# A change to a kernel

A Trainium2 kernel in raw Bass. Each change is traced through the code before it is run; then its result is given, and at the end why.

## The inputs

From the reference program:

~~~python
kernel_name = 'mk_decoder_preln_d1_seqx_r8_9339b6'
~~~

The reference program's inputs, by name, type and shape:

~~~text
x: float32 [16, 256, 128]
ctx_768: float32 [16, 1601, 96]
L0_attn_w_q: float32 [128, 128]
L0_attn_b_q: float32 [128]
L0_attn_w_k: float32 [128, 128]
L0_attn_b_k: float32 [128]
L0_attn_w_v: float32 [128, 128]
L0_attn_b_v: float32 [128]
L0_attn_w_out: float32 [128, 128]
L0_attn_b_out: float32 [128]
L0_xattn_Wq: float32 [128, 1024]
L0_xattn_Wk: float32 [96, 1024]
L0_xattn_Wv: float32 [96, 1024]
L0_xattn_Wo: float32 [1024, 128]
L0_xattn_bo: float32 [128]
L0_ffn_attention_mask: float32 [4, 1, 512, 512]
L0_ffn_position_ids: int32 [4, 512]
L0_ffn_router_w: float32 [128, 1]
L0_ffn_router_b: float32 [1]
L0_ffn_wq: float32 [128, 128]
L0_ffn_wk: float32 [128, 128]
L0_ffn_wv: float32 [128, 128]
L0_ffn_wo: float32 [128, 128]
L0_ffn_w1: float32 [128, 512]
L0_ffn_w2: float32 [512, 128]
L0_ffn_ln1: float32 [128]
L0_ffn_ln2: float32 [128]
~~~

## The kernel

This version passes the check below. Parts that the changes do not touch are left out, as marked.

~~~python
from collections import namedtuple
from contextlib import ExitStack
import numpy as np
import concourse.bass as bass
from concourse import mybir
F32 = mybir.dt.float32
BF16 = mybir.dt.bfloat16
F16 = mybir.dt.float16
I32 = mybir.dt.int32
ALU = mybir.AluOpType
ACT = mybir.ActivationFunctionType
AX_X = mybir.AxisListType.X
AX_XY = mybir.AxisListType.XY
P = 128
B, S, D = 16, 256, 128
T = S // P
NC, DC = 1601, 96
H, DH = 16, 64
KT = 13
KP = -(-NC // KT)
KFULL = NC - (KP - 1) * KT
HP = H // 2
QD = 4
MC = H * DC // P
QC = MC // QD
W2 = 2 * S
TILES = HP * KT
TOTAL = B * TILES
F = 512
FH, FD = 16, 8
CAP = S // 8
NSEL = CAP - 1
MB, MS = 4, 512
NG = B // 4
LN_EPS, RMS_EPS = 1e-5, 1e-6
ROPE_BASE = 10000.0
PRING = 10
ERING = 12
AV_LAG = 8
ROUND_LAG = 2
LO_LAG = 4
NQ = 4
NKEY = KT * KP // NQ
EARLY = 4
SA_SCALE = float(D) ** -0.5
TURN = (6.28125, 0.00193500518798828125, 3.0199159819560e-07)
MAGIC = 1.5 * 2.0 ** 23
REST = 2.0 ** -6
KEEP = 1.0 - REST
SHIFT = 6
EXPONENT = 0x7F800000
SHIFT_ROW = 4096.0
LEAST = -3.0e38
PI = 3.1415925
Step = namedtuple("Step", "kind a i")
def self_attention(b):
    return [(k, b) for k in ("ln_stats0", "ln0", "sa_t", "sa_qk", "sa_v", "sa_s", "sa_turn", "sa_o",
                             "ln_stats1", "sa_n2", "sa_f")]
def chosen(gq):
    kinds = ((1, "c_gather"), (0, "c_rs1"), (0, "c_ra1"), (1, "c_turn"), (1, "c_qkm"), (0, "c_rope"), (1, "c_val"),
             (1, "c_tqk"), (0, "c_keys"), (1, "c_sc"), (1, "c_texp"), (0, "c_den"), (1, "c_att"), (1, "c_tatt"),
             (1, "c_po"), (0, "c_rs2"), (0, "c_ra2"), (1, "c_thid"), (1, "c_up"), (1, "c_down"))
    return [(u, (k, gq)) for u, k in kinds] + [(1, ("c_scat", gq, b4)) for b4 in range(4)]
SA_PLACES = (4, 6, 8, 10, 30, 32, 56)
SEL_PLACE = 34
TURN_PLACES = (58, 60, 62, 64)
SIGMA_PLACE = 71
CHOSEN_PLACES = (82, 84, 86, 88, 90, 97)
Q_LEAD, MAX_LEAD, ROW_LEAD = 38, 35, 9
def beside_plan():
    at = {}
    for gq in range(NG - 1):
        places = iter([TILES * b + k for b in range(4 * gq + 4, 4 * gq + 8) for k in CHOSEN_PLACES])
        n = 0
        for uses_bank, step in chosen(gq):
            n = next(p for p in places if p > n) if uses_bank else n + 1
            at.setdefault(n // TILES, []).append((n % TILES, step))
    return at
def transposes_of(b):
    return [("ctx_t", b, part, t0, min(t0 + 7, KT)) for part in range(2) for t0 in (0, 7)]
def context_of(b):
    return [(k, b, x) for k in ("ctx_hi", "ctx_lo") for x in range(2)]
def spread(steps, first, last):
    return [(first + k * (last - first + 1) // len(steps), step) for k, step in enumerate(steps)]
def ahead(n):
    todo = [(KT * hp - Q_LEAD, ("q", n, hp)) for hp in range(HP)]
    for h in range(0, H, EARLY):
        first = KT * h // 2
        start = 1 if n == 0 and h == EARLY else first - MAX_LEAD
        for k, ht in spread(range(T * h, T * h + T * EARLY), start, first - ROW_LEAD - 3):
            todo += [(k, ("diff", n, ht)), (k + 1, ("base", n, ht)), (k + 2, ("fold", n, ht))]
        todo += [(first - ROW_LEAD, ("placemax", n, h, h + EARLY))]
    return todo
# ... lines 94 to 97 left out
        after = AV_LAG + KT + 5
# ... lines 99 to 164 left out
SPARE = {
# ... lines 166 to 173 left out
    def __init__(self, eng):
        self.eng, self.seen = eng, {}
    def wait_ge(self, sem, value):
        if self.seen.get(id(sem), 0) < value:
            self.eng.wait_ge(sem, value)
            self.seen[id(sem)] = value
def build(nc, a, out):
    with ExitStack() as ctx:
        def sb(name, shape, dt=F32, until=ctx):
            return until.enter_context(nc.sbuf_tensor(name, shape, dt))
        sems = {}
        def sg(name):
            if name not in sems:
                sems[name] = ctx.enter_context(nc.semaphore(name))
            return sems[name]
        pe, act, dve, pool, sp = nc.tensor, nc.scalar, nc.vector, nc.gpsimd, nc.sync
        PS = ctx.enter_context(nc.psum_tensor("PS", [P, 8, 512], F32))
# ... lines 191 to 216 left out
        X = sb("X", [P, B * T, D])
        XW = D + 1 + FD
        X3 = sb("X3", [P, 4, T, XW])
        GT = sb("GT", [P, 4, T, CAP])
# ... lines 221 to 232 left out
        XS = sb("XS", [P, XW])
# ... lines 234 to 240 left out
        QK = sb("QK", [P, 2, FH, 2, FD // 2])
        QR = sb("QR", [P, 2, FH, 2, FD // 2])
        rt = sb("rt", [P, 2, 2 * FH, FD // 2])
        fqkT = sb("fqkT", [P, 2, P])
        VX = sb("VX", [P, 4, FH // 4, 32])
        KX = sb("KX", [P, 4, FH, CAP])
        SC = sb("SC", [P, FH, CAP])
        fmx = sb("fmx", [P, FH])
        fden = sb("fden", [P, FH])
        ON = sb("ON", [P, FH, FD])
        oT = sb("oT", [P, P])
        XA = sb("XA", [P, D])
# ... lines 253 to 255 left out
        HT = spread_keys[:, 0, :].rearrange("p (f n) -> p f n", n=P)
        eT = spread_keys[:, 1, :].rearrange("p (h q) -> p h q", q=P)
        hn4 = spread_keys[:, 2, :].rearrange("p (b r k) -> p b r k", b=4, r=4)
        GS = spread_keys[:, 3, 0:T * P].rearrange("p (t q) -> p t q", q=P)
        X2T = sb("X2T", [P, 2, 2, S], BF16)
        G = sb("G", [P, 2, H, DC], BF16)
        M = sb("M", [P, MC, D])
        rden_u = sb("rden_u", [P, 2, 4])
        Cf = sb("Cf", [KP, KT, DC])
        Ch = [sb(f"Ch{i}", [KP, KT, DC + 1], F16) for i in range(2)]
        Cl = [sb(f"Cl{i}", [KP, KT, DC + 1], F16) for i in range(2)]
        ChT = [sb(f"ChT{i}", [DC + 1, KT, KP], F16) for i in range(2)]
        ClT = [sb(f"ClT{i}", [DC, KT, KP], F16) for i in range(2)]
        AH = sb("AH", [DC + 1, H * S], F16)
        AL = sb("AL", [DC, H * S], F16)
        KD = [sb(f"KD{i}", [DC, 2 * NKEY], F16) for i in range(2)]
        over = sb("over", [P, 2, 2, NKEY])
        cmx = sb("cmx", [KP, 1])
        top = sb("top", [P, 4])
        sigma = sb("sigma", [P, 4])
        u_scale = sb("u_scale", [P, 4])
        U = [sb(f"U{i}", [P, 4, DC + 1]) for i in range(2)]
        Un = [sb(f"Un{i}", [P, T, 4, DC]) for i in range(2)]
        UT = sb("UT", [P, T, QC, P])
        pmax = sb("pmax", [P, 2, H * T])
        mh = sb("mh", [H * T, P], F16)
        xn = sb("xn", [P, T, D])
        xT = sb("xT", [P, S])
        qT = sb("qT", [P, S])
        kT = sb("kT", [P, S])
        vp = sb("vp", [P, T, D])
        nm = sb("nm", [P, T])
        den = sb("den", [P, T])
        rden = sb("rden", [P, T])
        ex = sb("ex", [P, T, S])
        exT = sb("exT", [P, T, T, P])
        xn2 = sb("xn2", [P, T, D])
        raw = ctx.enter_context(ExitStack())
        wv, woutT, brow = (sb(n, [P, P], until=raw) for n in ("wv", "woutT", "brow"))
        big = {n: sb(n, [P, HP, D if n in ("xWqT", "xWo") else DC], until=raw)
               for n in ("xWqT", "xWkT", "xWo")}
        wvd = sb("wvd", [P, HP, 320], until=raw)
        raw.close()
        PF = sb("PF", [KP, PRING, W2])
        EH = sb("EH", [KP, ERING, W2], F16)
        EL = sb("EL", [KP, ERING, W2], F16)
        x_dram = a["x"].rearrange("b (p t) d -> p b t d", t=T)
        out_dram = out.rearrange("b (p t) d -> p b t d", t=T)
        X4 = X[:, :, :].rearrange("p (b t) d -> p b t d", t=T)
        rows = [slice(32 * b4, 32 * b4 + 32) for b4 in range(4)]
        GM_BANKS = ((2, 3, 4, 5), (0, 1, 6, 4))
        G2 = G[:, :, :, :].rearrange("p w (j e) c -> p w e j c", e=2)
        M_CHUNKS = [of for m in range(HP // 2)
                    for of in (((2 * m, 0),), ((2 * m, P), (2 * m + 1, -64)), ((2 * m + 1, 64),))]
        CONST_IDENT, CONST_HALF, CONST_ALL = 4, 5, 28
        HALVES = (slice(0, 7), slice(7, KT))
        order = whole_order()
        at = {(s.kind, *s.a): s.i for s in order}
        spare = [s for s in order if s.kind in SPARE]
        spare_place = {(s.kind, *s.a): k for k, s in enumerate(spare)}
        tail_from = spare_place["c_gather", NG - 1]
        M_PLACED = {}
        for s in order:
            if s.kind == "placemax":
                for hp in range(s.a[1] // 2, s.a[2] // 2):
                    M_PLACED[s.a[0], hp] = 16 * s.i
        def rounded(p):
            return (sg("eh_act"), p // 4 + 1) if p % 4 == 0 else (sg("eh_dve"), p // 4 * 3 + p % 4)
        def lowered(p):
            return (sg("lo_dve"), p // 4 + 1) if p % 4 == 0 else (sg("lo_pool"), p // 4 * 3 + p % 4)
        def bank_of(s):
            k = spare_place[(s.kind, *s.a)] - tail_from
            return 7 if k < 0 else k % 8
        def left(s):
            return sg(SPARE[s.kind]), s.i * (T if s.kind == "sel_row" else 1)
        def freed(s):
            k = spare_place[(s.kind, *s.a)]
            before = k - 1 if k < tail_from else k - 8
            if before < 0 or tail_from <= k < tail_from + 8:
                return None
            return left(spare[before])
        fold_of = {s.a: s.i for s in order if s.kind == "fold"}
        def tensor_program():
            w = Waits(pe)
            def bank_free(s):
                k = spare_place[(s.kind, *s.a)]
                if tail_from <= k < tail_from + 8:
                    w.wait_ge(*left(spare[tail_from - 1]))
                    w.wait_ge(sg("u"), B * HP)
                    w.wait_ge(sg("relu"), len(fold_of))
                    w.wait_ge(sg("fold"), len(fold_of))
                    w.wait_ge(sg("ex"), TOTAL)
                elif freed(s):
                    w.wait_ge(*freed(s))
                return bank_of(s)
            for s in order:
                k, i = s.kind, s.i
                if k == "st":
                    n, = s.a
                    b, hp, t = n // TILES, n % TILES // KT, n % KT
                    j, kb = b % 2, n % 2
                    cs = slice(hp * W2, (hp + 1) * W2)
                    w.wait_ge(sg("in_negmax"), M_PLACED[b, hp])
                    w.wait_ge(sg("q_lo"), at["q", b, hp])
                    w.wait_ge(sg("ct"), 4 * (b + 1))
                    if n >= 2:
                        w.wait_ge(sg("ex"), n - 1)
                    else:
                        w.wait_ge(sg("m_done"), 4)
                    w.wait_ge(sg("const"), CONST_ALL)
                    o = PS[0:KP, 4 + kb, :]
                    pe.matmul(o, ChT[j][:, t, :], AH[:, cs], start=True, stop=False)
                    pe.matmul(o, ClT[j][:, t, :], AL[:, cs], start=False, stop=True).then_inc(sg("st"), 1)
                elif k == "av":
                    n, = s.a
                    b, hp, t = n // TILES, n % TILES // KT, n % KT
                    j, r = b % 2, n % ERING
                    kr = KP if t < KFULL else KP - 1
                    w.wait_ge(*rounded(n // 2))
                    w.wait_ge(*lowered(n // 2))
                    w.wait_ge(sg("c_split"), 2 * (b + 1))
                    w.wait_ge(sg("const"), CONST_ALL)
                    if t == 0 and n > 0:
                        w.wait_ge(sg("u"), b * HP + hp)
                    for q in range(4):
                        qs, u0 = slice(q * P, (q + 1) * P), q * (DC + 1)
                        pe.matmul(PS[:, 6, u0:u0 + DC + 1], EH[0:kr, r, qs], Ch[j][0:kr, t, :],
                                  start=(t == 0 and q == 0), stop=False, skip_group_check=True)
                        m = pe.matmul(PS[:, 6, u0:u0 + DC + 1], EL[0:kr, r, qs], Cl[j][0:kr, t, :], start=False,
                                      stop=(t == KT - 1), skip_group_check=True)
                    m.then_inc(sg("av"), 1)
                elif k in ("diff", "base"):
                    b, ht = s.a
                    j, bank = b % 2, 2 if k == "diff" else 0
                    w.wait_ge(sg("keys"), b + 1)
                    w.wait_ge(sg("q_hi"), at["q", b, ht // 4])
                    if i > 1:
                        w.wait_ge(sg("relu" if k == "diff" else "fold"), i - 1)
                    else:
                        w.wait_ge(sg("g_lo"), 4)
                    src = KD[j][:, :] if k == "diff" else ChT[j][0:DC, :, :].rearrange("p t k -> p (t k)")
                    for n in range(2):
                        m = pe.matmul(PS[:, bank + n, 0:NKEY], AH[0:DC, ht * P:(ht + 1) * P],
# ... lines 399 to 429 left out
                elif k == "ctx_t":
# ... lines 431 to 436 left out
                    for t in range(t0, t1):
                        m = pe.transpose(bank[:, (t - t0) * KP:(t - t0 + 1) * KP], src[:, t, 0:DC], identb[0:KP, 0:KP])
                    m.then_inc(sg("ct_mm"), 1)
                elif k == "placemax":
# ... lines 441 to 445 left out
                elif k == "sigma":
                    w.wait_ge(sg("cmx"), i)
                    bank_free(s)
                    pe.transpose(PS[:, 7, 0:KP], cmx[:, :].to_broadcast([KP, P]),
                                 ident[0:KP, 0:KP]).then_inc(sg("sg_mm"), 1)
                elif k == "sa_t":
                    w.wait_ge(sg("xn"), i)
# ... lines 453 to 639 left out
        def scalar_program():
            w = Waits(act)
            for s in order:
                k, i = s.kind, s.i
                if k == "st":
                    n, = s.a
                    w.wait_ge(sg("st"), n + 1)
                    if n >= PRING:
                        w.wait_ge(*lowered((n - PRING) // 2))
                    act.activation(PF[:, n % PRING, :], PS[0:KP, 4 + n % 2, :], ACT.Exp).then_inc(sg("ex"), 1)
                elif k == "round" and s.a[0] % 4 == 0:
                    n = 2 * s.a[0] + 1
                    f, r = n % PRING, n % ERING
                    w.wait_ge(sg("ex"), n + 1)
                    if n >= ERING:
                        w.wait_ge(sg("av"), n - ERING + 1)
                    act.activation(EH[:, r - 1:r + 1, :], PF[:, f - 1:f + 1, :], ACT.Copy,
                                   scale=KEEP).then_inc(sg("eh_act"), 1)
                elif k == "av":
                    n, = s.a
                    if n % KT == KT - 1:
                        x = n // KT
                        w.wait_ge(sg("av"), n + 1)
                        if x >= 2:
                            w.wait_ge(sg("un"), x - 1)
# ... lines 665 to 677 left out
                elif k == "q":
# ... lines 679 to 682 left out
                    act.activation(AH[0:DC, hp * W2:(hp + 1) * W2], PS[0:DC, 7, :], ACT.Copy,
                                   scale=KEEP).then_inc(sg("q_hi"), 1)
                elif k == "ctx_t":
                    b, part, t0, t1 = s.a
# ... lines 687 to 689 left out
                    act.activation((ChT, ClT)[part][b % 2][0:DC, t0:t1, :],
                                   PS[0:DC, 7, :].bitcast(F16)[:, 0:(t1 - t0) * KP].rearrange(
                                       "p (t k) -> p t k", k=KP), ACT.Copy).then_inc(sg("ct"), 1)
                elif k == "placemax":
                    b, h0, h1 = s.a
# ... lines 695 to 697 left out
                    act.activation(mh[0:n, :], PS[0:n, 7, 0:P], ACT.Copy,
                                   scale=-1.0 / (KEEP * SHIFT_ROW)).then_inc(sg("pm_hi"), 1)
                elif k == "ctx_scale":
                    b, = s.a
                    w.wait_ge(sg("sigma"), b + 1)
                    act.activation(Cf[:, :, :], Cf[:, :, :], ACT.Copy,
                                   scale=sigma[0:KP, b % 4:b % 4 + 1]).then_inc(sg("c_scaled"), 1)
                elif k == "ctx_hi":
                    b, x = s.a
                    w.wait_ge(sg("c_scaled"), b + 1)
                    if b >= 2:
                        w.wait_ge(sg("av"), (b - 1) * TILES)
                        w.wait_ge(sg("ct_mm"), 4 * (b - 1))
                    act.activation(Ch[b % 2][:, HALVES[x], 0:DC], Cf[:, HALVES[x], :], ACT.Copy,
# ... lines 712 to 726 left out
                elif k == "sa_s":
# ... lines 728 to 730 left out
                    for t in range(T):
                        m = act.activation(ex[:, t, :], PS[:, 7, t * S:(t + 1) * S], ACT.Exp,
                                           bias=nm[:, t:t + 1], accum_out=den[:, t:t + 1])
                    m.then_inc(sg("sa_ex"), 1)
                elif k == "sa_turn":
# ... lines 736 to 739 left out
                elif k == "sa_f":
# ... lines 741 to 743 left out
                    act.activation(X2T[:, 0, b % 2, :], PS[:, 7, 0:S], ACT.Copy,
                                   scale=u_scale[:, b % 4:b % 4 + 1]).then_inc(sg("x2_hi"), 1)
                elif k == "gm" and s.a[1] < 2:
                    q, even = s.a
                    w.wait_ge(sg("g_mm"), 2 * q + even + 1)
# ... lines 749 to 759 left out
                    w.wait_ge(sg("ctn_mm"), i)
                    act.activation(hnT[:, :], PS[:, bank_of(s), 0:P], ACT.Copy).then_inc(sg("c_hnT"), 1)
                elif k == "c_qkm":
                    w.wait_ge(sg("cq_mm"), i)
                    w.wait_ge(sg("c_msel"), i)
                    act.activation(QK[:, :, :, :, :].rearrange("p w h u f -> p (w h u f)"),
                                   PS[:, bank_of(s), S:2 * S], ACT.Copy).then_inc(sg("c_qk"), 1)
                elif k == "c_tqk":
                    w.wait_ge(sg("ctq_mm"), i)
                    act.activation(fqkT[:, :, :], PS[:, bank_of(s), 0:2 * P].rearrange("p (w q) -> p w q", q=P),
                                   ACT.Copy).then_inc(sg("c_fqk"), 1)
                elif k == "c_sc":
                    w.wait_ge(sg("c_scs"), i)
                    act.activation(SC[:, :, 0:NSEL], SC[:, :, 0:NSEL], ACT.Exp).then_inc(sg("c_exp"), 1)
                elif k == "c_texp":
                    w.wait_ge(sg("cte_mm"), i)
                    act.activation(eT[:, :, :], PS[:, bank_of(s), :].rearrange("p (h q) -> p h q", q=P),
                                   ACT.Copy).then_inc(sg("c_eT"), 1)
                elif k == "c_tatt":
                    w.wait_ge(sg("cta_mm"), i)
                    act.activation(oT[:, :], PS[:, bank_of(s), 0:P], ACT.Copy).then_inc(sg("c_oT"), 1)
                elif k == "c_thid":
                    w.wait_ge(sg("cth_mm"), i)
                    act.activation(hn2T[:, :], PS[:, bank_of(s), 0:P], ACT.Copy).then_inc(sg("c_hn2T"), 1)
                elif k == "c_up":
                    w.wait_ge(sg("cu_mm"), i)
                    act.activation(HT[:, :, :], PS[:, bank_of(s), :].rearrange("p (f n) -> p f n", n=P),
                                   ACT.Gelu_apprx_tanh).then_inc(sg("c_ht"), 1)
        def vector_program():
            w = Waits(dve)
            dve.memset(wvd[:, :, :], 0.0).then_inc(sg("wvd_zero"), 1)
            def normalize(which, b, dst_of, done):
                w.wait_ge(sg(f"ln_rstd{which}"), b + 1)
                for t in range(T):
                    m = dve.tensor_scalar(dst_of(t), X[:, T * b + t, :], mv[:, which, t, 0:1],
                                          rstd[:, which, t:t + 1], ALU.subtract, ALU.mult)
                m.then_inc(sg(done), 1)
            for s in order:
                k, i = s.kind, s.i
                if k == "round" and s.a[0] % 4:
                    n = 2 * s.a[0] + 1
                    f, r = n % PRING, n % ERING
                    w.wait_ge(sg("ex"), n + 1)
                    if n >= ERING:
                        w.wait_ge(sg("av"), n - ERING + 1)
                    dve.tensor_scalar(EH[:, r - 1:r + 1, :], PF[:, f - 1:f + 1, :], KEEP, None,
                                      ALU.mult).then_inc(sg("eh_dve"), 1)
                elif k == "lo" and s.a[0] % 4 == 0:
                    n = 2 * s.a[0] + 1
                    f, r = n % PRING, n % ERING
                    w.wait_ge(sg("ex"), n + 1)
                    w.wait_ge(*rounded(n // 2))
                    if n >= ERING:
                        w.wait_ge(sg("av"), n - ERING + 1)
                    dve.tensor_tensor(EL[:, r - 1:r + 1, :], PF[:, f - 1:f + 1, :], EH[:, r - 1:r + 1, :],
                                      ALU.subtract).then_inc(sg("lo_dve"), 1)
                elif k == "keys":
                    b, = s.a
                    keys = ChT[b % 2][0:DC, :, :].rearrange("p t k -> p (t k)")
                    w.wait_ge(sg("ct"), 4 * b + 2)
                    if b >= 2:
                        w.wait_ge(sg("diff_mm"), fold_of[b - 2, T * H - 1])
                    dve.tensor_tensor(KD[b % 2][:, :], keys[:, 2 * NKEY:4 * NKEY], keys[:, 0:2 * NKEY],
                                      ALU.subtract).then_inc(sg("keys"), 1)
                elif k == "fold":
                    b, ht = s.a
                    w.wait_ge(sg("relu"), i)
                    w.wait_ge(sg("base_mm"), i)
                    o = over[:, i % 2, :, :]
                    dve.tensor_tensor_reduce(out=o, in0=o, in1=PS[:, 0:2, 0:NKEY], scale=1.0, scalar=LEAST, op0=ALU.add,
                                             op1=ALU.max, accum_out=pmax[:, b % 2, ht:ht + 1]).then_inc(sg("fold"), 1)
                elif k == "q":
                    b, hp = s.a
                    cs = slice(hp * W2, (hp + 1) * W2)
                    w.wait_ge(sg("q_hi"), i)
                    if b >= 1:
                        w.wait_ge(sg("st"), (b - 1) * TILES + (hp + 1) * KT)
                    dve.tensor_tensor(AL[:, cs], PS[0:DC, 7, :], AH[0:DC, cs],
                                      ALU.subtract).then_inc(sg("q_lo"), 1)
                elif k == "norm":
                    x, = s.a
                    w.wait_ge(sg("u"), x + 1)
                    if x >= 2:
                        w.wait_ge(sg("un"), x - 1)
                    dve.reciprocal(rden_u[:, x % 2, :], U[x % 2][:, :, DC]).then_inc(sg("u_r"), 1)
                elif k == "proj":
                    b, qd = s.a
                    w.wait_ge(sg("pj_mm"), i)
                    w.wait_ge(sg("bo_added"), b + 1)
                    w.wait_ge(sg("pj_x"), i - 1)
                    dve.tensor_tensor(X[:, T * b:T * b + T, :], PS[:, 7, 0:T * D].rearrange("p (t d) -> p t d", d=D),
                                      X[:, T * b:T * b + T, :], ALU.add).then_inc(sg("pj_x"), 1)
                elif k == "ctx_max":
                    b, = s.a
                    w.wait_ge(sg("in_ctx"), 48 * (b + 1))
                    w.wait_ge(sg("sg_mm"), b)
                    dve.tensor_reduce(cmx[:, :], Cf[:, :, :], AX_XY, ALU.max, apply_absolute_value=True).then_inc(sg("cmx"), 1)
                elif k == "sigma":
                    b, = s.a
                    j = b % 4
                    e, inverse = top[:, j:j + 1], sigma[:, j:j + 1]
                    w.wait_ge(sg("sg_mm"), i)
                    dve.tensor_reduce(e, PS[:, 7, 0:KP], AX_X, ALU.max).then_inc(sg("sg_max"), 1)
                    w.wait_ge(sg("sg_max"), i)
                    dve.tensor_scalar(e, e, 2.0 ** -60, None, ALU.max).then_inc(sg("sg_step"), 1)
                    w.wait_ge(sg("sg_step"), 3 * i - 2)
                    dve.tensor_scalar(e.bitcast(I32), e.bitcast(I32), EXPONENT, None, ALU.bitwise_and).then_inc(sg("sg_step"), 1)
                    w.wait_ge(sg("sg_step"), 3 * i - 1)
                    dve.tensor_scalar(inverse.bitcast(I32), e.bitcast(I32), -1.0, float((254 + SHIFT + 6) << 23), ALU.mult,
                                      ALU.add).then_inc(sg("sg_step"), 1)
                    w.wait_ge(sg("sg_step"), 3 * i)
                    dve.tensor_scalar(u_scale[:, j:j + 1], top[:, j:j + 1], 2.0 ** -SHIFT, None,
                                      ALU.mult).then_inc(sg("sigma"), 1)
                elif k == "ctx_lo":
                    b, x = s.a
                    w.wait_ge(sg("c_hi"), 2 * b + x + 1)
                    if b >= 2:
                        w.wait_ge(sg("av"), (b - 1) * TILES)
                        w.wait_ge(sg("ct_mm"), 4 * (b - 1))
                    dve.scalar_tensor_tensor(out=Cl[b % 2][:, HALVES[x], 0:DC], in0=Ch[b % 2][:, HALVES[x], 0:DC],
                                             scalar=-KEEP / REST, in1=Cf[:, HALVES[x], :], op0=ALU.mult,
                                             op1=ALU.add).then_inc(sg("c_split"), 1)
                elif k in ("ln_stats0", "ln_stats1", "ln_stats2"):
                    b, which = s.a[0], int(k[-1])
                    if which == 0:
                        w.wait_ge(sg(f"in_x{min(b, 2)}"), 16 if b < 2 else 16 * (B - 2))
                        w.wait_ge(sg("xn"), i - 1)
                    elif which == 1:
                        w.wait_ge(sg("sa_x1"), i)
                        w.wait_ge(sg("xn2"), i - 1)
                    else:
                        w.wait_ge(sg("pj_x"), at["proj", b, QD - 1])
                        w.wait_ge(sg("x3"), i - 1)
# ... lines 893 to 903 left out
                elif k == "sa_qk":
                    w.wait_ge(sg("sa_qk_mm"), i)
                    w.wait_ge(sg("sa_s_mm"), i - 1)
                    dve.tensor_scalar(qT[:, :], PS[:, 7, 0:S], cols[:, 0:1], SA_SCALE, ALU.add,
                                      ALU.mult).then_inc(sg("sa_q"), 1)
                elif k == "sa_s":
# ... lines 910 to 913 left out
                elif k == "sa_o":
# ... lines 915 to 920 left out
                    for t in range(T):
                        m = dve.scalar_tensor_tensor(out=X[:, T * b + t, :], in0=PS[:, 7, t * P:(t + 1) * P],
                                                     scalar=rden[:, t:t + 1], in1=X[:, T * b + t, :],
                                                     op0=ALU.mult, op1=ALU.add)
                    m.then_inc(sg("sa_x1"), 1)
                elif k == "sa_n2":
# ... lines 927 to 929 left out
                elif k == "sa_f":
                    b, = s.a
                    w.wait_ge(sg("x2_hi"), i)
                    dve.scalar_tensor_tensor(out=X2T[:, 1, b % 2, :], in0=PS[:, 7, 0:S],
                                             scalar=u_scale[:, b % 4:b % 4 + 1],
                                             in1=X2T[:, 0, b % 2, :], op0=ALU.mult,
                                             op1=ALU.subtract).then_inc(sg("x2_lo"), 1)
                elif k == "wvo":
                    w.wait_ge(sg("wvo_mm"), 1)
                    w.wait_ge(sg("in_wvo"), 64)
                    dve.tensor_copy(wvo[:, :], PS[:, 7, 0:P])
                    dve.tensor_tensor(crow[:, :], PS[:, 7, P:2 * P], brow[:, :], ALU.add).then_inc(sg("crow"), 1)
                elif k == "gm":
                    q, part = s.a
                    even, bank = part % 2, GM_BANKS[q][part]
                    js = slice(4 * q, 4 * q + 4)
                    if part < 2:
                        w.wait_ge(sg("g_hi"), 2 * q + even + 1)
                        g = PS[:, bank, :].rearrange("p (h c) -> p h c", c=P)[:, :, 0:DC]
                        dve.scalar_tensor_tensor(out=G2[:, 1, even, js, :], in0=g, scalar=DH ** -0.5,
                                                 in1=G2[:, 0, even, js, :], op0=ALU.mult,
                                                 op1=ALU.subtract).then_inc(sg("g_lo"), 1)
                    else:
                        w.wait_ge(sg("m_mm"), 2 * q + even + 1)
                        c0 = (2 * q + even) * QC
                        dve.tensor_copy(M[:, c0:c0 + QC, :], PS[:, bank, 0:QC * P].rearrange(
                            "p (c d) -> p c d", d=P)).then_inc(sg("m_done"), 1)
                elif k == "trig":
# ... lines 958 to 967 left out
                    dve.tensor_scalar(turns[:, :, :], ang[:, :, :], float(1 / (2 * np.pi)), MAGIC, ALU.mult,
                                      ALU.add).then_inc(sg("trig_step"), 1)
                    w.wait_ge(sg("trig_step"), 3)
                    dve.tensor_scalar(turns[:, :, :], turns[:, :, :], -MAGIC, None, ALU.add).then_inc(sg("trig_step"), 1)
                    for j, part in enumerate(TURN):
                        w.wait_ge(sg("trig_step"), 4 + j)
                        dve.scalar_tensor_tensor(out=ang[:, :, :], in0=turns[:, :, :], scalar=-part, in1=ang[:, :, :],
                                                 op0=ALU.mult, op1=ALU.add).then_inc(sg("trig_step"), 1)
                    tr = trig[:, :, :, :, :].rearrange("p b t w f -> p (b t) w f")
                    w.wait_ge(sg("trig_step"), 7)
                    dve.tensor_scalar(tr[:, :, 0, :], ang[:, :, :], float(np.pi / 2), None,
                                      ALU.add).then_inc(sg("trig_step"), 1)
                    w.wait_ge(sg("trig_step"), 8)
                    dve.tensor_scalar(turns[:, :, :], tr[:, :, 0, :], PI, -2 * np.pi, ALU.is_gt,
                                      ALU.mult).then_inc(sg("trig_step"), 1)
                    w.wait_ge(sg("trig_step"), 9)
                    dve.tensor_tensor(tr[:, :, 0, :], tr[:, :, 0, :], turns[:, :, :], ALU.add).then_inc(sg("trig_step"), 1)
                    w.wait_ge(sg("trig_step"), 10)
                    dve.tensor_scalar(tr[:, :, 0, :], tr[:, :, 0, :], -PI, PI, ALU.max, ALU.min).then_inc(sg("trig_step"), 1)
                    dve.tensor_scalar(tr[:, :, 1, :], ang[:, :, :], -PI, PI, ALU.max, ALU.min).then_inc(sg("trig_step"), 1)
                elif k == "sel_w":
# ... lines 989 to 1004 left out
                    dve.tensor_scalar(X3[:, j, :, D], wraw[:, b % 2, :], rbc[:, 0:1], None,
                                      ALU.add).then_inc(sg("sel_w"), 1)
                elif k == "sel_count":
                    b, t = s.a
# ... lines 1009 to 1016 left out
                    dve.scalar_tensor_tensor(out=junk[:, 4 + t, :], in0=row, scalar=wt,
                                             in1=lower[:, t, :, :].rearrange("p u q -> p (u q)"), op0=ALU.is_equal,
                                             op1=ALU.mult, accum_out=cnt[:, j, 2, t:t + 1]).then_inc(sg("sel_cnt"), 1)
                elif k == "sel_rank":
                    b, = s.a
# ... lines 1022 to 1039 left out
                elif k in ("c_rs1", "c_rs2"):
                    n = int(k[-1])
                    x = XS[:, 0:D] if n == 1 else XA[:, :]
                    w.wait_ge(sg("cg_xs" if n == 1 else "c_xa"), i)
                    dve.tensor_tensor_reduce(out=sq[:, :], in0=x, in1=x, scale=1.0, scalar=0.0, op0=ALU.mult,
                                             op1=ALU.add, accum_out=ss[:, n - 1:n]).then_inc(sg(f"c_ss{n}"), 1)
                elif k in ("c_ra1", "c_ra2"):
                    n = int(k[-1])
# ... lines 1048 to 1060 left out
                elif k == "c_rope":
# ... lines 1062 to 1071 left out
                    w.wait_ge(sg("c_rt"), i)
                    dve.tensor_tensor(dst[:, :, 0, :], dst[:, :, 0, :], rt[:, 0, :, :], ALU.subtract)
                    dve.tensor_tensor(dst[:, :, 1, :], dst[:, :, 1, :], rt[:, 1, :, :], ALU.add).then_inc(sg("c_rope"), 1)
                elif k == "c_val":
                    w.wait_ge(sg("cv_mm"), i)
# ... lines 1077 to 1088 left out
                elif k == "c_sc":
                    w.wait_ge(sg("csc_mm"), i)
                    w.wait_ge(sg("const"), CONST_ALL)
                    dve.scalar_tensor_tensor(
# ... lines 1093 to 1095 left out
                        in1=msel[:, 0:NSEL].rearrange("p (o k) -> p o k", o=1).to_broadcast([P, FH, NSEL]),
                        op0=ALU.mult, op1=ALU.add).then_inc(sg("c_sc0"), 1)
                    w.wait_ge(sg("c_sc0"), i)
                    dve.tensor_reduce(fmx[:, :], SC[:, :, 0:NSEL], AX_X, ALU.max).then_inc(sg("c_fmx"), 1)
                    w.wait_ge(sg("c_fmx"), i)
                    dve.tensor_tensor(SC[:, :, 0:NSEL], SC[:, :, 0:NSEL],
                                      fmx[:, :].rearrange("p (h o) -> p h o", o=1).to_broadcast([P, FH, NSEL]),
                                      ALU.subtract).then_inc(sg("c_scs"), 1)
                elif k == "c_den":
                    w.wait_ge(sg("c_exp"), i)
                    dve.tensor_reduce(fden[:, :], SC[:, :, 0:NSEL], AX_X, ALU.add).then_inc(sg("c_d0"), 1)
                    w.wait_ge(sg("c_d0"), i)
                    dve.reciprocal(fden[:, :], fden[:, :]).then_inc(sg("c_den"), 1)
# ... lines 1109 to 1114 left out
                elif k == "c_po":
                    w.wait_ge(sg("cpo_mm"), i)
                    dve.tensor_tensor(XA[:, :], PS[:, bank_of(s), 0:D], XS[:, 0:D], ALU.add).then_inc(sg("c_xa"), 1)
                elif k == "c_thid":
                    w.wait_ge(sg("cth_mm"), i)
# ... lines 1120 to 1122 left out
                elif k == "c_down":
                    w.wait_ge(sg("cd_mm"), i)
                    dve.tensor_tensor(XA[:, :], PS[:, bank_of(s), 0:D], XA[:, :], ALU.add).then_inc(sg("c_x2"), 1)
                    w.wait_ge(sg("c_x2"), i)
                    dve.tensor_scalar(XA[:, :], XA[:, :], XS[:, D:D + 1], None, ALU.mult).then_inc(sg("c_proc"), 1)
                elif k == "c_scat":
                    gq, b4 = s.a
                    b = 4 * gq + b4
                    w.wait_ge(sg("cs_mm"), i)
                    dve.tensor_tensor(X[:, T * b:T * b + T, :], PS[:, bank_of(s), 0:T * D].rearrange(
                        "p (t d) -> p t d", d=D), X[:, T * b:T * b + T, :], ALU.add).then_inc(sg("c_out"), 1)
        def pool_program():
            w = Waits(pool)
            made = 0
            def const(ins):
                nonlocal made
                made += 1
                ins.then_inc(sg("const"), 1)
                w.wait_ge(sg("const"), made)
            def rsqrt(dst, var, n, scale, eps, eps_done, done, i):
                pool.tensor_scalar(dst, var, scale, eps, ALU.mult, ALU.add).then_inc(sg(eps_done), 1)
                w.wait_ge(sg(eps_done), i)
                pool.tensor_tensor(dst, dst, minus_half[:, 0:n], ALU.pow).then_inc(sg(done), 1)
            for t in (ident, identb):
                const(pool.memset(t[:, :], 0.0))
                const(pool.affine_select(out=t[:, :], in_=t[:, :], compare_op=ALU.not_equal, fill=1.0,
                                         base=0, pattern=[[-1, P]], channel_multiplier=1))
            assert made == CONST_IDENT
            const(pool.memset(minus_half[:, :], -0.5))
            assert made == CONST_HALF
            for s in order:
                k, i = s.kind, s.i
                if k == "consts":
                    const(pool.memset(lower[:, :, :, :], 1.0))
                    const(pool.memset(headmask[:, :], 1.0))
                    const(pool.memset(blockmask[:, :], 1.0))
                    for f in range(FD // 2):
                        inv = float(np.float32(1.0) / np.power(np.float32(ROPE_BASE), np.float32(2 * f / FD)))
                        const(pool.memset(inv_freq[:, f:f + 1], inv))
                    for t in range(T):
                        const(pool.affine_select(out=lower[:, t, :, :], in_=lower[:, t, :, :], compare_op=ALU.is_gt,
                                                 fill=0.0, base=t, pattern=[[-1, T], [-T, P]], channel_multiplier=T))
                    bm = blockmask[:, :].rearrange("p (h d) -> p h d", d=FD)
                    const(pool.affine_select(out=headmask[:, :], in_=headmask[:, :], compare_op=ALU.is_ge, fill=0.0,
                                             base=0, pattern=[[-FD, FH]], channel_multiplier=1))
                    const(pool.affine_select(out=bm, in_=bm, compare_op=ALU.is_ge, fill=0.0,
                                             base=0, pattern=[[-32, 4], [0, FD]], channel_multiplier=1))
                    const(pool.affine_select(out=headmask[:, :], in_=headmask[:, :], compare_op=ALU.is_ge, fill=0.0,
                                             base=FD - 1, pattern=[[FD, FH]], channel_multiplier=-1))
                    const(pool.affine_select(out=bm, in_=bm, compare_op=ALU.is_ge, fill=0.0,
                                             base=31, pattern=[[32, 4], [0, FD]], channel_multiplier=-1))
                    const(pool.iota(sloti[:, :], pattern=[[1, CAP]], base=0, channel_multiplier=0))
                    const(pool.tensor_copy(slots[:, :], sloti[:, :]))
                    const(pool.memset(slots[:, NSEL:CAP], -1.0))
                    for j in range(2):
                        const(pool.memset(ChT[j][DC:DC + 1, :, :], SHIFT_ROW))
                        const(pool.memset(Ch[j][:, :, DC:DC + 1], 1.0))
                        const(pool.memset(Cl[j][:, :, DC:DC + 1], 1.0))
                    const(pool.memset(SC[:, :, NSEL:CAP], 0.0))
                    assert made == CONST_ALL
                elif k in ("ln_stats0", "ln_stats1", "ln_stats2"):
                    which = int(k[-1])
                    w.wait_ge(sg(f"ln_mv{which}"), i)
                    rsqrt(rstd[:, which, :], mv[:, which, :, 1], T, 1.0, LN_EPS, f"ln_eps{which}", f"ln_rstd{which}", i)
                elif k == "lo" and s.a[0] % 4:
                    n = 2 * s.a[0] + 1
                    f, r = n % PRING, n % ERING
                    w.wait_ge(sg("ex"), n + 1)
                    w.wait_ge(*rounded(n // 2))
                    if n >= ERING:
                        w.wait_ge(sg("av"), n - ERING + 1)
                    pool.tensor_tensor(EL[:, r - 1:r + 1, :], PF[:, f - 1:f + 1, :], EH[:, r - 1:r + 1, :],
                                       ALU.subtract).then_inc(sg("lo_pool"), 1)
                elif k == "norm":
                    x, = s.a
                    b, qd = x // HP, x % HP // 2
                    w.wait_ge(sg("u_r"), x + 1)
                    w.wait_ge(sg("ut_mm"), T * max(0, b * QD + qd - 1))
                    pool.tensor_tensor(
                        Un[qd % 2][:, :, 2 * (x % 2):2 * (x % 2) + 2, :].rearrange("p t h c -> p h t c"),
                        U[x % 2][:, :, 0:DC].rearrange("p (h t) c -> p h t c", t=T),
                        rden_u[:, x % 2, :].rearrange("p (h t o) -> p h t o", t=T, o=1).to_broadcast([P, 2, T, DC]),
                        ALU.mult).then_inc(sg("un"), 1)
                elif k == "sa_turn":
                    b, = s.a
                    w.wait_ge(sg("xn"), i)
                    w.wait_ge(sg("crow"), 1)
                    for t in range(T):
                        m = pool.tensor_tensor(X[:, T * b + t, :], X[:, T * b + t, :], crow[:, :], ALU.add)
                    m.then_inc(sg("sa_xc"), 1)
                elif k == "sa_n2":
                    b, = s.a
                    w.wait_ge(sg("xn2"), i)
                    w.wait_ge(sg("in_wvo"), 64)
                    for t in range(T):
                        m = pool.tensor_tensor(X[:, T * b + t, :], X[:, T * b + t, :], xbo[:, :], ALU.add)
                    m.then_inc(sg("bo_added"), 1)
                elif k == "c_gather":
                    gq, = s.a
                    w.wait_ge(sg("sel"), 4 * gq + 4)
                    for t in range(T):
                        m = pool.tensor_copy(GTt[:, t, :].rearrange("p (b k) -> p b k", k=CAP), GT[:, :, t, :])
                    m.then_inc(sg("cg_gtt"), 1)
                elif k in ("c_rs1", "c_rs2"):
                    n = int(k[-1])
                    w.wait_ge(sg(f"c_ss{n}"), i)
                    rsqrt(ss[:, n - 1:n], ss[:, n - 1:n], 1, 1.0 / D, RMS_EPS, f"c_eps{n}", f"c_rms{n}", i)
                elif k == "c_turn":
                    w.wait_ge(sg("c_hnT"), i)
                    pool.tensor_copy(hn4[:, :, :, :], hnT[:, :].rearrange("p (b o k) -> p b o k", o=1, k=32)
# ... lines 1233 to 1241 left out
        def sync_program():
            w = Waits(sp)
            def row(name):
                return a[name].rearrange("(o n) -> o n", o=1).to_broadcast([P, a[name].shape[0]])
            def load_x(b):
                sp.dma_start(X4[:, b, :, :], x_dram[:, b, :, :]).then_inc(sg(f"in_x{min(b, 2)}"), 16)
            def load_context(b):
                c, upto = a["ctx_768"], (KP - 1) * KT
                if b >= 1:
                    w.wait_ge(sg("c_split"), 2 * b)
                sp.dma_start(Cf[0:KP - 1, :, :],
                             c[b, 0:upto, :].rearrange("(p t) d -> p t d", t=KT)).then_inc(sg("in_ctx"), 16)
                sp.dma_start(Cf[KP - 1:KP, 0:KFULL, :],
                             c[b, upto:NC, :].rearrange("(o t) d -> o t d", o=1)).then_inc(sg("in_ctx"), 16)
                sp.dma_start(Cf[KP - 1:KP, KFULL:KT, :],
                             c[b, NC - (KT - KFULL):NC, :].rearrange("(o t) d -> o t d", o=1)).then_inc(sg("in_ctx"), 16)
            load_x(0)
# ... lines 1259 to 1285 left out
            for s in order:
# ... lines 1287 to 1289 left out
                elif k == "load_rest":
                    for b in range(2, B):
                        load_x(b)
                    for n, t in (("wq", fwq[:, 0, :]), ("wk", fwq[:, 1, :]), ("wv", fwv[:, :]), ("wo", fwo[:, :]),
                                 ("w1", fw1[:, :]), ("w2", fw2[:, :, :])):
                        src = a["f" + n]
                        sp.dma_start(t, src.rearrange("(j p) n -> p j n", p=P) if n == "w2" else src).then_inc(
                            sg("in_fw"), 16)
                    for mb in range(MB):
# ... lines 1299 to 1317 left out
_NAMES = {
# ... lines 1319 to 1325 left out
_TRANSPOSED = {
# ... lines 1327 to 1329 left out
def kernel(**inputs):
# ... lines 1331 to 1334 left out
    for names, flip in ((_NAMES, False), (_TRANSPOSED, True)):
        for name, source in names.items():
# ... lines 1337 to 1339 left out
            aps[name] = nc.dram_tensor(f"in_{name}", v.shape, mybir.dt.from_np(v.dtype), kind="ExternalInput").ap()
    out = nc.dram_tensor("out_x", (B, S, D), F32, kind="ExternalOutput").ap()
# ... lines 1342 to 1345 left out
~~~

## The check

Each version is built for the chip and then run in the instruction-level simulator with its race detector on. The run must end, and the outputs must be finite and agree with the reference within bounds. A version can fail by a data race, a semaphore race, a deadlock, NaN or inf, wrong values, a read of memory that it has not written, or a refusal by the build. The simulator fills memory that was never written with NaN and refuses most reads of bytes that still belong to an earlier tile.

## Change 1, to the kernel above

~~~diff
--- before.py
+++ after.py
@@ -299,6 +299,7 @@
         PF = sb("PF", [KP, PRING, W2])
         EH = sb("EH", [KP, ERING, W2], F16)
         EL = sb("EL", [KP, ERING, W2], F16)
+        esum = sb("esum", [KP, ERING // 2])
         x_dram = a["x"].rearrange("b (p t) d -> p b t d", t=T)
         out_dram = out.rearrange("b (p t) d -> p b t d", t=T)
         X4 = X[:, :, :].rearrange("p (b t) d -> p b t d", t=T)
@@ -322,7 +323,7 @@
         def rounded(p):
             return (sg("eh_act"), p // 4 + 1) if p % 4 == 0 else (sg("eh_dve"), p // 4 * 3 + p % 4)
         def lowered(p):
-            return (sg("lo_dve"), p // 4 + 1) if p % 4 == 0 else (sg("lo_pool"), p // 4 * 3 + p % 4)
+            return sg("lo_pool"), p + 1
         def bank_of(s):
             k = spare_place[(s.kind, *s.a)] - tail_from
             return 7 if k < 0 else k % 8
@@ -802,17 +803,8 @@
                     w.wait_ge(sg("ex"), n + 1)
                     if n >= ERING:
                         w.wait_ge(sg("av"), n - ERING + 1)
-                    dve.tensor_scalar(EH[:, r - 1:r + 1, :], PF[:, f - 1:f + 1, :], KEEP, None,
-                                      ALU.mult).then_inc(sg("eh_dve"), 1)
-                elif k == "lo" and s.a[0] % 4 == 0:
-                    n = 2 * s.a[0] + 1
-                    f, r = n % PRING, n % ERING
-                    w.wait_ge(sg("ex"), n + 1)
-                    w.wait_ge(*rounded(n // 2))
-                    if n >= ERING:
-                        w.wait_ge(sg("av"), n - ERING + 1)
-                    dve.tensor_tensor(EL[:, r - 1:r + 1, :], PF[:, f - 1:f + 1, :], EH[:, r - 1:r + 1, :],
-                                      ALU.subtract).then_inc(sg("lo_dve"), 1)
+                    dve.tensor_scalar(EH[:, r - 1:r + 1, :], PF[:, f - 1:f + 1, :], KEEP, None, ALU.mult, ALU.add,
+                                      accum_out=esum[:, r // 2:r // 2 + 1]).then_inc(sg("eh_dve"), 1)
                 elif k == "keys":
                     b, = s.a
                     keys = ChT[b % 2][0:DC, :, :].rearrange("p t k -> p (t k)")
@@ -1184,7 +1176,7 @@
                     which = int(k[-1])
                     w.wait_ge(sg(f"ln_mv{which}"), i)
                     rsqrt(rstd[:, which, :], mv[:, which, :, 1], T, 1.0, LN_EPS, f"ln_eps{which}", f"ln_rstd{which}", i)
-                elif k == "lo" and s.a[0] % 4:
+                elif k == "lo":
                     n = 2 * s.a[0] + 1
                     f, r = n % PRING, n % ERING
                     w.wait_ge(sg("ex"), n + 1)
~~~

### Trace

1. Hunks in order.
 - (a) `esum = sb("esum", [KP, ERING // 2])`: new F32 SBUF tensor [124, 6], 24 bytes per partition, allocated after EL.
 - (b) `lowered(p)` now returns `sg("lo_pool"), p + 1` for every p.
 - (c) The DVE `round` gains `ALU.add` and `accum_out=esum[:, r // 2:r // 2 + 1]`. The DVE `lo` branch for p % 4 == 0 is removed, so `lo_dve` loses its printed producer.
 - (d) Pool's branch becomes `elif k == "lo":`, so Pool writes every pair of EL.

2. Constants. KP = ceil(1601/13) = 124, PRING = 10, ERING = 12, W2 = 512. A pair p covers tiles 2p and 2p+1, with n = 2p+1. TOTAL = 16·8·13 = 1664 tiles, so p runs from 0 to 831.

3. Index of esum. For p=1, n=3, r=3, column 1. For p=5, n=11, r=11, column 5. For p=7, n=15, r=3, column 1. For p=831, n=1663, r = 1663 − 138·12 = 7, column 3. The column is p mod 6, always 0 to 5, inside six columns. r is always odd because ERING is even.

4. Does esum overlay live bytes? It follows `raw.close()`, as PF, EH and EL do. These take 20480 + 12288 + 12288 = 45056 bytes per partition. The closed stack held 3·512 + 4096 + 3072 + 4096 + 10240 = 23040 bytes. With stack allocation in the printed order, esum starts beyond the former raw region, so the `wvd` memset and the raw loads do not meet it. The full SBUF total cannot be formed because several allocations are left out; growth is 24 bytes plus any padding.

5. Is the new DVE form legal? `tensor_scalar(EH..., PF..., KEEP, None, ALU.mult, ALU.add, accum_out=...)` has one SBUF tensor input, an immediate, an F16 SBUF output and an F32 [124, 1] accumulator. The Trainium skill's VectorE page treats a tensor_scalar with an accumulator output as an existing form, made of a main instruction and an accumulator read. The column offset is a multiple of 4 bytes. The accumulator dtype is F32, not F16 and not int32, so low-precision accumulation does not arise at esum.

6. Could op1=add change EH itself? The second scalar is None, so there is no operand to add elementwise; add is left as the reduction for the accumulator. EH then remains PF·0.984375 rounded to F16. Should add instead have been elementwise, it would have no value to use and the build would have to object; the printed lines do not define this builder call, so a small doubt remains. EH has the same bytes as before under the first reading. esum has no printed reader, so its sum cannot affect the output.

7. Are successive esum writes ordered? Column 1 is written at p=1 and p=7. At p=7, n=15, DVE waits `av >= 4`. The av of tile 3 on PE waited on `rounded(1)` = (eh_dve, 1), raised by the p=1 instruction. The chain is eh_dve, then av, then DVE, so the rewrite follows completion. The middle pair p=401 and the last p=831 have the same distance of six pairs. Where a p % 4 == 0 pair intervenes, ACT writes EH and leaves esum alone, which only lengthens the gap. No other engine touches esum.

8. Counts of lo_pool. Pool raises once per `lo` step. After p=0 it is 1, after p=1 it is 2, after p=4 it is 5, after p=831 it is 832. `lowered(4)` asks for 5, which needs pairs 0 to 4 when Pool issues lo steps in pair order, as the former per-residue counts also require. The order generator is partly left out. With one engine producing it, each waiter's target names pair p. The former formula for p=4 used lo_dve 2; both printed consumers, av on PE and st on ACT, go through `lowered`. No printed wait names `lo_dve` directly.

9. Does Pool have the waits for p % 4 == 0? The kept branch waits `ex >= n+1`, `rounded(n // 2)` and, for n >= 12, `av >= n-ERING+1`. For p=0: ex 2 and eh_act 1, then EL[0:2] from PF[0:2] and EH[0:2]. For p=8: n=17, f=7, r=5, ex 18, eh_act 3, av 6; EL slots 4 and 5 last belonged to tiles 4 and 5, whose reads finish at av 6. For p=828: n=1657, f=7, r=1, eh_act 208, av 1646, which covers the former tile 1645. These match the removed DVE waits exactly.

10. PF reuse. ACT writes PF for n=10 after `lowered(0)` = lo_pool 1. That lo waited on eh_act 1, so both readers of PF[0:2] are done. For n=12 it waits on lo_pool 2, whose lo waited on eh_dve 1. The accumulating round also finishes before its increment is used, so its longer execution does not expose PF.

11. EH reuse. DVE or ACT rewriting a pair waits on av for the same slot, and av waits on both `rounded` and `lowered`. Pool's reading of EH is therefore finished too.

12. Removed waits on DVE: ex, eh_act and av for p % 4 == 0. Did later DVE work lean on them? `keys`, `fold`, `q`, `norm`, `ctx_lo` and `sigma` each print their own waits, and rounds of the other three residues still wait on ex and av. Only DVE's direct knowledge of eh_act vanishes; the ACT outputs DVE consumes in printed branches have their own semaphores (among them q_hi, u, c_hi, x2_hi). The left-out branches cannot be checked here.

13. Reverse direction: PE and ACT lose lo_dve as evidence of DVE progress. Printed sharing has separate evidence: ACT's U rewrite waits `un`, whose Pool producer waited `u_r`; st waits `q_lo`; av waits `c_split`. Left-out waits, including ACT's q and relu, stay unjudged.

14. Can the moved work deadlock? For lo(p), ex, round and av(n−11) are produced on other engines by steps that DVE needed at the same place in the order. Pool already served p+1, p+2 and p+3 with identical distances. For st n=10 the need is only lo(0), and nothing in lo(0) needs st 10. No cycle follows from these lines, though `whole_order` is partly left out.

15. Pool's operands are legal: EL, PF and EH are all SBUF, and no PSUM is involved. Neighbouring lo steps work on different ring pairs, and reuse is guarded by av. The extra load slows Pool but creates no new access without a semaphore.

16. Weighing: no printed fault remains. The riskiest new access is the repeated esum write, closed by `w.wait_ge(sg("av"), n - ERING + 1)` with av's wait on `rounded`. Remaining risks are the builder's reading of add with a None scalar, the unformed space total, and hidden reliance on DVE progress. The forecast is a pass.

Verdict before the run: it passes the check (chance of passing: 83 in 100).

### Result

The version passed the check. It also gave the right result on a Trainium2 chip.

## Why change 1 passed

A near version failed with a data race:

~~~text
RaceCondition: Single-core race (core 0)
WRITE(esum) without proper synchronization with prior op WRITE(esum) which is DVE instruction #75, but this WRITE is only synchronized with DVE instructions through #74.
Prior Instruction I-35090 : DVE TensorScalarPtr wait:S[ex]>=4 out=[dt.float16@EH_set+1024:[[6144, 124], [1, 1024]], dt.float32@esum_set:[[1, 124], [1, 1]]] in=[dt.float32@PF_set+1024:[[5120, 124], [1, 1024]], 0.984375] op0=AluOpType.mult reverse0=False op1=AluOpType.add reverse1=False apply_transpose=False is_tensor_scalar_addr=False is_scalar_tensor_tensor=False is_tensor_tensor_scan=False negate_second_output=False  update:S[eh_dve]++1
[cut]
~~~

From that version to this one:

~~~diff
--- before.py
+++ after.py
@@ -300,5 +300,5 @@
         EH = sb("EH", [KP, ERING, W2], F16)
         EL = sb("EL", [KP, ERING, W2], F16)
-        esum = sb("esum", [KP, 1])
+        esum = sb("esum", [KP, ERING // 2])
         x_dram = a["x"].rearrange("b (p t) d -> p b t d", t=T)
         out_dram = out.rearrange("b (p t) d -> p b t d", t=T)
@@ -805,5 +805,5 @@
                         w.wait_ge(sg("av"), n - ERING + 1)
                     dve.tensor_scalar(EH[:, r - 1:r + 1, :], PF[:, f - 1:f + 1, :], KEEP, None, ALU.mult, ALU.add,
-                                      accum_out=esum[:, 0:1]).then_inc(sg("eh_dve"), 1)
+                                      accum_out=esum[:, r // 2:r // 2 + 1]).then_inc(sg("eh_dve"), 1)
                 elif k == "keys":
                     b, = s.a
~~~

The easiest place to break was `accum_out=esum[:, r // 2:r // 2 + 1]`: DVE writes `esum` in every round with p % 4 != 0. Since r = (2p+1) mod 12, the column is p mod 6, so a column returns after six pairs at the earliest.

Column 1 is written at p=1 and next at p=7. There n=15, and `w.wait_ge(sg("av"), n - ERING + 1)` asks for av 4. PE raises that count for tile 3 after `w.wait_ge(*rounded(n // 2))`, which is `eh_dve` 1, the increment of the p=1 write. The rewrite is therefore ordered through PE.

The near version had `sb("esum", [KP, 1])` and `esum[:, 0:1]`, so every round hit one column. The message's prior op, I-35090, waits `ex` >= 4 and writes EH at offset 1024, which is p=1. The later write is not named; it is likely p=2, n=5, where n < ERING skips the av wait and only `ex` is awaited. `ex` comes from ACT and says nothing about the DVE write.

The message points to the rule: one DVE write over another needs a semaphore path or an explicit drain, and DVE issue order does not count. EL is safe because Pool's branch keeps the same `ex`, `rounded` and `av` waits.

The trace in hindsight. Step 7 decided it: column 1 at p=1 and p=7, av 4, `eh_dve` 1, all confirmed on recount. Steps 8 to 10 also recount correctly: 832 `lo_pool` increments, and at p=828 eh_act 208 and av 1646. 

The result settles step 6's doubt. The build accepted `ALU.mult, ALU.add` with a None scalar, the near message shows 0.984375 as the sole scalar with op1 add, and the right outputs mean EH was not disturbed. It also settles the unformed space total in step 4 and the hidden orderings left open in steps 12 and 13.

Steps 8 and 14 rested on the partly left-out `whole_order`; steps 12 and 13 on left-out branches.

To carry over. When an accumulator output is added to an instruction repeated in a ring, give it a column per ring slot and check that the slot's reuse wait leads back to the earlier write's completion. Even a result that nothing reads is a write that the race detector checks.
